# A change to a kernel

A Trainium2 kernel in raw Bass. Each change is traced through the code before it is run; then its result is given, and at the end why.

## The inputs

From the reference program:

~~~python
kernel_name = 'mk_seq_preln_d1_jaxref_r8_3473b1'
~~~

The reference program's inputs, by name, type and shape:

~~~text
L0_attn_tokens: float32 [16, 256, 128]
L0_attn_Wqg: float32 [128, 1280]
L0_attn_Wkv: float32 [128, 1280]
L0_attn_Wout: float32 [1024, 128]
L0_ffn_gate_kernel: float32 [128, 16]
L0_ffn_gate_bias: float32 [16]
L0_ffn_w_gate: float32 [16, 128, 64]
L0_ffn_w_up: float32 [16, 128, 64]
L0_ffn_w_down: float32 [16, 64, 128]
L0_ffn_sw_gate: float32 [128, 128]
L0_ffn_sw_up: float32 [128, 128]
L0_ffn_sw_down: float32 [128, 128]
~~~

## The kernel

This version passes the check below. Parts that the changes do not touch are left out, as marked.

~~~python
import math
from contextlib import ExitStack
import concourse.bass as bass
from concourse import mybir
F32 = mybir.dt.float32
F32R = mybir.dt.float32r
I32 = mybir.dt.int32
ALU = mybir.AluOpType
ACT = mybir.ActivationFunctionType
AX = mybir.AxisListType
P = 128
EPS_LN = 1e-5
# ... lines 13 to 17 left out
def kernel_body(nc, tokens, Wqg, Wkv, Wout, gate_kernel, gate_bias,
                               w_gate, w_up, w_down, sw_gate, sw_up, sw_down, out):
    B, N, D = tokens.shape
# ... lines 21 to 23 left out
    H = Wout.shape[0] // DV
    DK = Wqg.shape[1] // H - DV
# ... lines 26 to 28 left out
    NG = 4
# ... lines 30 to 35 left out
    SKIP = ("-", "skip", 0)
    FILL = [
# ... lines 38 to 40 left out
        [("F", "gu", 3), ("O", "rT", 0), ("P", "g", 2), ("F", "cD", 0), ("F", "gu", 4), ("O", "rB", 0), ("O", "rB", 1)],
        [("F", "gu", 5), ("L", "xT", 0), ("P", "g", 3), ("F", "gu", 6), ("O", "rB", 2), ("O", "rB", 3)],
        [("O", "y", 0), ("O", "y", 1)],
        [("L", "qk", 0), ("L", "qk", 1), ("L", "v", 0), ("F", "gu", 7)],
        [("L", "v", 1), ("F", "gu", 8), ("O", "x2T", 0), ("L", "v", 2), SKIP, SKIP],
    ]
    ENDS = {
        -2: [
            [("L", "xT", 0)], [("L", "qk", 0), ("L", "qk", 1), ("L", "v", 0)], [("L", "qs", 0), ("L", "kf", 0)],
            [("L", "v", 1), SKIP], [], [], [], [],
# ... lines 51 to 55 left out
        0: [
            [], [("P", "qk", 0), ("P", "qk", 1), ("A", "g", 1)], [("P", "v", 0), ("A", "g", 2), ("P", "v", 1)],
            [("P", "v", 2), ("A", "g", 3)], [("P", "v", 3), ("N", "ones", 0), ("L", "xT", 0)],
            [("N", "nT", 0), ("L", "qk", 0), ("L", "qk", 1)], [("P", "g", 0), ("L", "v", 0), ("P", "g", 1)],
            [("L", "v", 1), ("L", "v", 2), SKIP],
        ],
        1: [
            [("A", "g", 2), ("P", "v", 3), ("N", "ones", 0)], [("N", "nT", 0), ("A", "g", 3)], [("F", "gu", 0), ("P", "g", 0), ("P", "g", 1)],
            [("O", "rT", 0), ("P", "g", 2), ("O", "rB", 0), ("O", "rB", 1)],
            [("L", "xT", 0), ("P", "g", 3), ("O", "rB", 2), ("O", "rB", 3)], [("L", "qk", 0), ("O", "y", 0), ("O", "y", 1)], [("L", "qk", 1), ("L", "v", 0)],
            [("L", "v", 1), ("O", "x2T", 0), ("L", "v", 2)],
        ],
        B - 2: FILL[:4] + [[("F", "gu", 5), ("P", "g", 3), ("O", "rB", 2), ("O", "rB", 3)], FILL[5], [("F", "gu", 6), ("F", "gu", 7)],
                           [("F", "gu", 8), ("O", "x2T", 0), SKIP, SKIP, SKIP, SKIP]],
        B - 1: [
            [("F", "lg", 0), ("N", "ones", 0), ("D", "y2", 0)], [("N", "nT", 0), ("D", "y2", 1)],
            [("F", "gu", 0), ("F", "gu", 1), ("F", "gu", 2)], [("O", "rT", 0), ("F", "gu", 3), ("O", "rB", 0), ("O", "rB", 1)],
            [("F", "cD", 0), ("F", "gu", 4), ("F", "gu", 5), ("O", "rB", 2), ("O", "rB", 3)], [("O", "y", 0), ("O", "y", 1)],
            [("F", "gu", 6), ("F", "gu", 7)], [("F", "gu", 8), ("O", "x2T", 0), SKIP],
        ],
        B: [
            [("F", "lg", 0), ("N", "ones", 0), ("F", "gu", 0), ("N", "nT", 0), ("D", "y2", 0), ("F", "gu", 1), ("F", "gu", 2),
# ... lines 78 to 84 stand in the diff
             ("F", "gu", 6), ("F", "cT", 0), ("F", "w2", 0), ("F", "gu", 7), ("F", "cB", 0), ("F", "cB", 1), ("F", "gu", 8),
             ("F", "cB", 2), ("F", "w2", 1), ("F", "cB", 3), ("F", "w2", 2), ("F", "w2", 3), ("F", "w2", 4)],
        ] + [[]] * (SLOTS - 1),
        B + 2: [[]] * SLOTS,
    }
    def fill(s):
        return ENDS.get(s, FILL)
    def order(s):
        return [job for slot in fill(s) for job in slot]
    assert all(len(plan) == SLOTS and sum(len(slot) for slot in plan) % 4 == 0 for plan in (FILL, *ENDS.values()))
    OFFSET = {"L": 2, "P": 1, "N": 1, "A": 0, "O": -1, "F": -2, "D": -3}
    JOBS = {"xT": 1, "qk": 2, "qs": NP // 2, "kf": 1, "ks": NP // 2 - 1, "v": 4, "g": 4, "ones": 1, "nT": 1, "rT": 1, "rB": 4, "y": 2,
            "x2T": 1, "lg": 1, "gu": FC, "cD": 1, "cT": 1, "cB": 4, "y2": 2}
# ... lines 98 to 106 left out
    def stages(s):
        on = {k for k, d in OFFSET.items() if k != "N" and 0 <= s + d < B}
        return on | {"N"} if on & {"P", "O"} else on
    FIRST_STEP, LAST_STEP = -2, B + 2
    with ExitStack() as ctx:
        def sb(name, shape, dt=F32):
            return ctx.enter_context(nc.sbuf_tensor(name, shape, dt))
        def sem(name):
            return ctx.enter_context(nc.semaphore(name))
# ... lines 116 to 141 left out
        qk_rows = [nc.dram_tensor(f"qk_rows{q}", [2 * 2 * NP * 2 * DK, N], F32, kind="Internal").ap() for q in range(2)]
# ... lines 143 to 186 left out
        ps_s = [ctx.enter_context(nc.psum_tensor(f"ps_s{k}", [P, 512], F32)) for k in range(2)]
# ... lines 188 to 205 left out
        bank = {}
        def place_banks(s):
            bank.clear()
            for n, job in enumerate(order(s)):
                bank[job] = bank[job[1:]] = ps_f[n % 4]
        x_loaded, x_back = ([sem(f"{name}{q}") for q in range(2)] for name in ("x_loaded", "x_back"))
        w_loaded = [sem(f"w_loaded{k}") for k in range(4)]
        c_loaded = sem("c_loaded")
        out_stored = sem("out_stored")
        consts_pool, consts_dve = sem("consts_pool"), sem("consts_dve")
        w_hi, w_lo = sem("w_hi"), sem("w_lo")
# ... lines 217 to 228 stand in the diff
        ln2_ready, x2t_ready, x2h_ready = sem("ln2_ready"), sem("x2t_ready"), sem("x2h_ready")
        silu_done, c_ready = sem("silu_done"), sem("c_ready")
        c_stored, c_spread, it_scaled, ch_t = sem("c_stored"), sem("c_spread"), sem("it_scaled"), sem("ch_t")
        pool_gated = sem("pool_gated")
        ch_l, ch_p, ch_o, ch_n, ch_f = (sem(f"ch_{k}") for k in "lponf")
        ch_norms = sem("ch_norms")
        rstd_copied = sem("rstd_copied")
        block = ctx.enter_context(nc.Block())
        def run_flat(step):
            for s in range(FIRST_STEP, LAST_STEP + 1):
                place_banks(s)
                step(s, s % 2, stages(s), s)
        def wait(eng, semaphore, value):
            if not isinstance(value, int) or value > 0:
# ... lines 243 to 255 stand in the diff
        def _(sp):
            def load_x(b, q):
                sp.dma_start(x_in[q][:], tokens[b].rearrange("(t p) d -> p t d", p=P)).then_inc(x_loaded[q], 16)
            load_x(0, 0)
            sp.dma_start(big[:, 0:HK + HV], Wqg).then_inc(w_loaded[0], 16)
            sp.dma_start(big[:, HK + HV:2 * (HK + HV)], Wkv).then_inc(w_loaded[3], 16)
            load_x(1, 1)
            sp.dma_start(wout[:], Wout.rearrange("(c p) n -> p c n", p=P)).then_inc(c_loaded, 16)
            sp.dma_start(wdown[:, 0:EC, :], w_down.rearrange("(c e) m h -> (e m) c h", e=2)).then_inc(c_loaded, 16)
            sp.dma_start(wdown[:, EC, :], sw_down).then_inc(c_loaded, 16)
            sp.dma_start(wroute[:], gate_kernel).then_inc(c_loaded, 16)
            sp.dma_start(bias[:], gate_bias.rearrange("(a e) -> a e", a=1).broadcast_to([P, E])).then_inc(c_loaded, 16)
            def load_experts():
                base = 0
                for k, w, sw in ((1, w_gate, sw_gate), (2, w_up, sw_up)):
                    sp.dma_start(raw_experts[:, base:base + E * M].rearrange("p (e m) -> p e m", m=M),
                                 w.rearrange("e h m -> h e m")).then_inc(w_loaded[k], 16)
                    sp.dma_start(raw_experts[:, base + E * M:base + FC * P], sw).then_inc(w_loaded[k], 16)
                    base += FC * P
            def load_half(half, ready):
                rows = qk_rows[1].rearrange("(l a k e d) n -> l a e d k n", l=2, a=2, e=2, d=DK)
                for e in range(2):
                    for slot in range(4):
                        at = 64 * e + DK * slot
                        for a, l in enumerate((slot // 2, slot % 2)):
# ... lines 281 to 294 stand in the diff
                    for slot in range(4):
                        at = 64 * e + DK * slot
# ... lines 297 to 306 stand in the diff
                sp.dma_start(c_rows.rearrange("e (c n) -> (e c) n", n=N), ctr[:]).then_inc(c_stored, 16)
                sp.wait_ge(c_stored, 16 * b + 16)
                wait(sp, it_scaled, 4 * b)
                for e in range(2):
                    sp.dma_start(cb[64 * e:64 * e + 64, :, :].rearrange("p c n -> p (c n)"),
                                 c_rows[e:e + 1, :].broadcast_to([64, NP * N])).then_inc(c_spread, 16)
            def step(s, q, on, at):
                if "D" in on:
                    sp.wait_ge(read["y2"], (s - 2) * 2)
                    sp.dma_start(out[s - 3].rearrange("(t p) d -> p t d", p=P), o_sb[:])\
                      .then_inc(out_stored, 16)
                if "A" in on:
                    wait(sp, read["y"], 2 * (s - 1))
                    sp.dma_start(x_res[q][:], tokens[s].rearrange("(t p) d -> p t d", p=P)).then_inc(x_back[q], 16)
                if "F" in on and at < B:
                    spread_combine(s - 2)
                if "L" in on:
                    b = s + 2
                    if b + 2 < B:
                        sp.wait_ge(ln1_ready, b + 1)
                        load_x(b + 2, q)
                    if b > 0:
                        sp.wait_ge(read["qk"], 2 * b + 2)
                        store_qk(b, q)
                        sp.wait_ge(qk_stored[q], stores(b) * 16)
                        wait(sp, scores_done, 16 * (b - 1))
                        if b == 1:
                            load_half(0, qk_first)
# ... lines 335 to 341 stand in the diff
        @block.gpsimd
        def _(pool):
            n = [0]
            def built(ins):
                n[0] += 1
                ins.then_inc(consts_pool, 1)
                pool.wait_ge(consts_pool, n[0])
            built(pool.memset(minus_half[:], -0.5))
            built(pool.memset(ident[:], 0.0))
            built(pool.affine_select(out=ident[:], in_=ident[:], compare_op=ALU.not_equal, fill=1.0, base=0,
                                     pattern=[[-1, P]], channel_multiplier=1))
# ... lines 353 to 366 left out
                                         pattern=[[-32, 4], [-1, 8]], channel_multiplier=1))
                built(pool.memset(head16[:], 1.0))
                built(pool.affine_select(out=head16[:], in_=head16[:], compare_op=ALU.is_ge, fill=0.0, base=8 * DK,
                                         pattern=[[-DK, 32]], channel_multiplier=1))
                built(pool.affine_select(out=head16[:], in_=head16[:], compare_op=ALU.is_ge, fill=0.0, base=DK - 1 - 8 * DK,
                                         pattern=[[DK, 32]], channel_multiplier=-1))
            def select_table():
                built(pool.memset(selraw, 0.0))
                for row in (0, H, 64, 64 + H):
                    view = selraw.rearrange("k c (e m) -> k c e m", e=2)
                    built(pool.affine_select(out=view, in_=view, compare_op=ALU.not_equal, fill=1.0, base=-row,
# ... lines 378 to 384 stand in the diff
            def gate_up_copies(b):
                for j in range(FC):
                    if gated_by_pool(b, j):
                        part = activations(b)[:, chunk(b, j), :]
                        pool.wait_ge(read["gu"], FC * b + j + 1)
                        pool.tensor_tensor(part, part, cb[:, j % NP, :], ALU.mult).then_inc(pool_gated, 1)
            def scale_values(b, half, ts):
                pool.wait_ge(vs_ready, b + 1)
                pool.wait_ge(read["v"], 4 * b + 4)
                for t in ts:
                    view = v[b % 3][:, t, half * 512:(half + 1) * 512].rearrange("p (h d) -> p h d", d=DV)
                    scale = vs[:, t, half * NP:(half + 1) * NP]
                    pool.tensor_tensor(view, view, broadcast(scale, [P, NP, DV], 2), ALU.mult).then_inc(v_normed, 1)
            def step(s, q, on, at):
                if at in (B, B + 1):
                    gate_up_copies(s - 2)
                for k in range(SLOTS):
                    if "A" in on:
# ... lines 403 to 405 left out
                    if k == (0 if at < 0 else 1) and "L" in on:
# ... lines 407 to 409 left out
                        tables()
                    if (at, k) == (-1, 1):
                        select_table()
                        square(0, 0)
                        square(0, 1)
                    if "P" in on and k == (7 if at == 0 else 4):
                        scale_values(s + 1, 0, (0, 1))
                    if "A" in on and k in (0, 1):
                        scale_values(s, 1, (k,))
                    if k == 6 and "O" in on:
                        pool.wait_ge(ch_n, 3 * s)
# ... lines 421 to 427 stand in the diff
                            pool.tensor_tensor(part, part, cb[:, 2 * j:2 * j + 2, :], ALU.mult).then_inc(it_scaled, 1)
            run_flat(step)
        @block.tensor
        def _(pe):
            pe.wait_ge(consts_dve, 1)
            weights = {"qk": 2, "v": 3, "g": 4, "lg": 5, "y": 5, "y2": 5, "gu": 7}
            BUSY = {(-2, "xT", 0): 18, (-2, "qk", 0): 7, (-2, "qk", 1): 2, (-2, "v", 0): 5}
            def keep_busy(n):
                for _ in range(n):
                    pe.matmul(ps_s[0][:, 0:N], rt[:, 0:P], rt[:], start=True, stop=True)
            def three(dst, stat, mov):
                pe.matmul(dst, stat[0], mov[0], start=True, stop=False)
                pe.matmul(dst, stat[0], mov[1], start=False, stop=False)
                return pe.matmul(dst, stat[1], mov[0], start=False, stop=True)
            def filler(stage, kind, j, s, q, on, at):
# ... lines 443 to 460 left out
                elif kind in ("qs", "kf", "ks"):
# ... lines 462 to 465 left out
                    for c in range(2):
                        rows = slice((m + c) % NG * P, ((m + c) % NG + 1) * P)
                        for l in range(2):
                            last = pe.matmul(ps[:, c * N:(c + 1) * N], qk_spread[:, a, l, rows],
# ... lines 470 to 477 left out
                elif kind == "ones":
                    sums = []
                    if "O" in on:
# ... lines 481 to 483 left out
                    if "P" in on:
                        pe.wait_ge(qk_squared, 2 * (s + 1) + 2)
                        sums.append([(head16[:], qk_sq[:, c // 2, c % 2, :]) for c in range(4)])
                    for i, tiles in enumerate(sums):
                        for c, (which, squared) in enumerate(tiles):
                            last = pe.matmul(ps[32 * c:32 * c + 32, 0:N], which, squared,
# ... lines 490 to 506 left out
                elif kind == "rB":
# ... lines 508 to 510 left out
                    for c in range(2):
                        for e in range(2):
                            rows, pair = slice(64 * e, 64 * e + 64), 2 * (j - 1 + e) + c
                            last = pe.matmul(bank[(stage, kind, j - 1 + e)][:, c * N:(c + 1) * N], sel[rows, pair, :],
                                             rt[rows, :], start=True, stop=True)
# ... lines 516 to 532 left out
                elif kind == "x2T":
# ... lines 534 to 540 left out
                elif kind == "gu":
                    if j == 0:
                        pe.wait_ge(read["x2T"], b + 1)
# ... lines 544 to 548 left out
                        if b < BY_DMA:
                            if c < EC and c % 2 == 0:
                                pe.wait_ge(it_scaled, 4 * b + c // 2 + 1)
                            if c == EC:
                                pe.wait_ge(read["gu"], FC * b + FC)
                        elif c == EC:
                            pe.wait_ge(pool_gated, gated_so_far(b, FC - 1 if b == B - 2 else 0))
                        elif c % 2 == 0:
                            pe.wait_ge(read["cB"], 4 * nth("cB", b) + c // 2 + 1)
                        last = pe.matmul(ps[:, 0:D], activations(b)[:, c, tok[j]], wdown[:, c, :],
                                         start=(c == 0), stop=(c == FC - 1))
                last.then_inc(done[kind], 1)
# ... lines 561 to 567 stand in the diff
                    for t in range(T):
                        last = pe.matmul(ps_s[t][:, 0:D], it[:, c, t * P:(t + 1) * P], wdown[:, c, :],
                                         start=(c == EC), stop=(c == EC - 1))
                        if c == EC - 1:
                            last.then_inc(done["y2"], 1)
            def wait_for_bank(n, s, at):
                m, d = n - 4, 0
                while True:
                    if m < 0:
                        d -= 1
                        m += len(order(at + d))
                    stage, kind, j = order(at + d)[m]
                    if stage in stages(at + d) and kind != "w2":
                        break
                    if at + d < FIRST_STEP:
# ... lines 583 to 588 stand in the diff
                    pe.wait_ge(read["kf" if k == 0 else "ks"], max(1, k // 2))
# ... lines 590 to 600 stand in the diff
                                         start=True, stop=True)
                        if t == T - 1:
                            last.then_inc(scores_done, 1)
            def step(s, q, on, at):
                if at == FIRST_STEP + 1:
                    pe.wait_ge(consts_pool, 14)
                if at == 1:
                    pe.wait_ge(consts_dve, 3)
                n = 0
                for k in range(SLOTS):
                    for stage, kind, j in fill(at)[k]:
                        if kind == "w2":
                            last_rows(j)
                        elif stage in on:
# ... lines 615 to 618 left out
                            filler(stage, kind, j, s, q, on, at)
                        n += 1
                    if (at, k) == (-1, 0):
                        scores(0, 0, 0)
                    if k < SLOTS - 1:
                        if "A" in on:
                            scores(s, q, k + 1)
                    elif "A" in stages(at + 1) and at >= 0:
                        scores(s + 1, 1 - q, 0)
                    if "A" in on:
                        wait(pe, aw_done, 8 * s + k)
                        if k in (0, 4):
                            pe.wait_ge(v_normed, 4 * s + (2 if k == 0 else 4))
                        for t in range(T):
# ... lines 633 to 639 stand in the diff
                        last.then_inc(values_done, 1)
            run_flat(step)
        @block.scalar
        def _(act):
            act.wait_ge(consts_pool, 1)
            act.activation(carrier2[:], minus_half[0:1, 0:1], ACT.Silu)
            act.wait_ge(w_loaded[0], 16)
            gq = big[:, 0:HK + HV].rearrange("p (h c) -> p h c", h=H)
            kv = big[:, HK + HV:2 * (HK + HV)].rearrange("p (h c) -> p h c", h=H)
            def heads(w, c):
                return w.rearrange("p (h c) -> p h c", c=c)
            act.activation(heads(wqk[0][:, 0:HK], DK), gq[:, :, 0:DK], ACT.Copy).then_inc(w_hi, 1)
            def key_value_weights():
                act.wait_ge(w_loaded[3], 16)
                act.activation(heads(wqk[0][:, HK:2 * HK], DK), kv[:, :, 0:DK], ACT.Copy).then_inc(w_hi, 1)
                act.activation(heads(wv[0][:], DV), kv[:, :, DK:], ACT.Copy).then_inc(w_hi, 1)
            def gate_weights():
                act.activation(heads(wg[0][:], DV), gq[:, :, DK:], ACT.Copy).then_inc(w_hi, 1)
            def expert_weights():
                act.wait_ge(w_loaded[1], 32)
                act.activation(weg[0][:], raw_experts[:, 0:FC * P], ACT.Copy).then_inc(w_hi, 1)
                act.wait_ge(w_loaded[2], 32)
# ... lines 662 to 668 stand in the diff
                b = s + OFFSET[stage]
                dst = heads3[b % 3][:, 2 * j:2 * j + 2, :]
                act.wait_ge(read["g"], 4 * b + j + 1)
                act.activation(dst, dst, ACT.Tanh).then_inc(gate_ready, 1)
            def evacuate(stage, kind, j, s, q):
                b = s + OFFSET[stage]
                pq = 1 - q
                ps = bank[(stage, kind, j)]
                count = nth(kind, b) * JOBS[kind] + j + 1
                if kind == "xT":
                    wait(act, done["g"], 4 * (b - 1))
                    act.wait_ge(done[kind], count)
                    act.activation(xh[b % 2][:], ps[:, 0:N], ACT.Copy).then_inc(xh_ready, 1)
                elif kind == "qk":
                    whole = ps[:].rearrange("p (c n) -> p c n", n=N)
                    if not low_parts_alone(b):
                        wait(act, qk_stored[1 - b % 2], stores(b - 1) * 16)
# ... lines 686 to 688 left out
                    wait(act, done["ones"], b)
# ... lines 690 to 694 left out
                elif kind == "v":
                    if j == 0:
                        wait(act, values_done, 8 * (b - 2))
                    act.wait_ge(done[kind], count)
                    act.activation(v[b % 3][:, j // 2, (j % 2) * 512:(j % 2 + 1) * 512], ps[:], ACT.Copy)
                    wait(act, sums_done, 4 * b + j - 1)
                    act.activation(squares_at(j), ps[:], ACT.Square).then_inc(read[kind], 1)
                elif kind == "g":
                    if j == 0:
                        wait(act, done["y"], 2 * (b - 2))
                    act.wait_ge(done[kind], count)
                    dst = heads3[b % 3][:, 2 * j:2 * j + 2, :]
                    act.activation(dst, ps[:].rearrange("p (c n) -> p c n", n=N), ACT.Silu).then_inc(read[kind], 1)
# ... lines 708 to 710 left out
                elif kind in ("rT", "cT"):
                    spread, uses = (rt, "rB") if kind == "rT" else (ct, "cB")
                    wait(act, done[uses], 4 * nth(uses, b))
                    act.wait_ge(done[kind], count)
                    rows = slice(0, (6 if kind == "rT" else 2) * H)
                    act.activation(spread[rows, :], ps[rows, 0:N], ACT.Copy).then_inc(read[kind], 1)
                elif kind == "cD":
                    wait(act, c_stored, 16 * b)
                    act.wait_ge(done[kind], count)
                    act.activation(ctr[:], ps[0:E, 0:N], ACT.Copy).then_inc(read[kind], 1)
                elif kind == "x2T":
                    wait(act, done["gu"], FC * b)
# ... lines 723 to 728 left out
                elif kind == "gu":
                    if j == 0:
                        if b == B - 2:
                            wait(act, done["y"], 2 * b + 2)
                        else:
                            wait(act, done["y2"], 2 * min(b, B - 2))
                    act.wait_ge(done[kind], count)
                    act.activation(activations(b)[:, chunk(b, j), :], ps[:, 0:N], ACT.Silu).then_inc(silu_done, 1)
                    if gated_by_pool(b, j):
                        wait(act, pool_gated, gated_so_far(b, j) - NP)
                        act.activation(cb[:, j % NP, :], ps[:, N:2 * N], ACT.Copy).then_inc(read[kind], 1)
            def step(s, q, on, at):
                for k in range(SLOTS):
                    if "A" in on:
                        if (at, k) != (0, 0):
                            rectify(s, k)
                    if ("A" in on and k > 0) or ("O" in on and k == 0):
                        pair, b = (k - 1, s) if k > 0 else (NP - 1, s - 1)
                        if pair == 0:
                            if at == 0:
                                act.wait_ge(w_lo, 4)
                            else:
                                wait(act, done["ones"], s + 2)
                        act.wait_ge(values_done, 8 * b + pair + 1)
# ... lines 753 to 755 left out
                    for stage, kind, j in fill(at)[k]:
                        if stage in on and kind != "w2":
                            evacuate(stage, kind, j, s, q)
                            if kind == "g" and stage == "A":
# ... lines 760 to 765 left out
                        if (kind, j) == ("gu", 1 if at == B else 0) and "O" in on:
                            act.wait_ge(n_ready, s)
                            act.activation(nn[:], nn[:], ACT.Tanh).then_inc(tanh_n, 1)
                    for stage, kind, j in fill(at)[k - 1] if k > 0 else ():
                        if kind == "g" and stage in on and stage == "P":
# ... lines 771 to 773 left out
        def _(dve):
            class Chain:
                def __init__(self, semaphore, per, b):
                    self.semaphore, self.per, self.b, self.n = semaphore, per, b, 0
                def __call__(self, ins, apart=False):
                    self.n += 1
                    assert self.n <= self.per
                    ins.then_inc(self.semaphore, 1)
                    dve.wait_ge(self.semaphore, self.b * self.per + self.n)
# ... lines 783 to 786 left out
            def seed(link):
                m, y = ss[:], roots
                link(dve.tensor_single_scalar(y.bitcast(I32), m.bitcast(I32), 1, ALU.logical_shift_right))
                link(dve.tensor_scalar(y.bitcast(I32), y.bitcast(I32), -1.0, RSQRT_MAGIC, ALU.mult, ALU.add))
            def newton(link):
                m, y, t = ss[:], roots, half_m[:]
                link(dve.tensor_tensor(t, m, y, ALU.mult))
                link(dve.scalar_tensor_tensor(out=t, in0=t, scalar=-0.5, in1=y, op0=ALU.mult, op1=ALU.mult))
                link(dve.scalar_tensor_tensor(out=y, in0=t, scalar=1.5, in1=y, op0=ALU.add, op1=ALU.mult))
# ... lines 796 to 805 left out
            def normed_rows(which, x, mv, rstd, dst, ready):
# ... lines 807 to 810 left out
                for t in range(T):
                    last = dve.scalar_tensor_tensor(out=dst[:, t, :], in0=x[:, t, :], scalar=mv[:, t, 0:1],
                                                    in1=seen[:, t:t + 1].broadcast_to([P, D]),
                                                    op0=ALU.subtract, op1=ALU.mult)
# ... lines 815 to 854 left out
            def low_parts(j, b, stage="L"):
                ps = bank[(stage, "qk", j)]
                if low_parts_alone(b):
# ... lines 858 to 860 left out
                    else:
                        dve.wait_ge(qk_stored[1], 16)
# ... lines 863 to 869 left out
            def sums(j, b):
                t, half = divmod(j, 2)
# ... lines 872 to 888 left out
            def head_norms(link, b, c):
                c = c[:].rearrange("p t h -> p (t h)")
                link(dve.tensor_tensor(n_too, n2, rn2, ALU.mult))
                dve.tensor_tensor(nn[:], n_too, c, ALU.mult).then_inc(n_ready, 1)
                link(dve.scalar_tensor_tensor(out=bound, in0=c, scalar=INV_EPS, in1=rn2, op0=ALU.mult, op1=ALU.min))
# ... lines 894 to 897 left out
            def value_scales(link, b, c):
# ... lines 899 to 901 left out
                wait(dve, v_normed, 4 * b)
                dve.tensor_tensor(vs[:], rnv, rk2[:], ALU.mult).then_inc(vs_ready, 1)
            def head_scales(link, b):
                dve.wait_ge(tanh_n, b + 1)
                link(dve.tensor_tensor(scales, nn[:].rearrange("p (t h) -> p t h", t=T),
                                       bound.rearrange("p (t h) -> p t h", t=T), ALU.mult))
                both = broadcast(scales, [P, T, 2, H], 2)
                link(dve.tensor_copy(rs[:, :, 0::4, :].bitcast(F32R), both))
                dve.tensor_tensor(rs[:, :, 1::4, :], both, rs[:, :, 0::4, :], ALU.subtract).then_inc(r_ready, 1)
            def split(link, dst, src, ready):
                hi = dst[:, :, 0, :]
                link(dve.tensor_copy(hi.bitcast(F32R), src))
                dve.tensor_tensor(dst[:, :, 1, :], src, hi, ALU.subtract).then_inc(ready, 1)
            def route_scores(link, b):
                dve.wait_ge(read["lg"], b + 1)
                for dst in (sc_too, sc[:]):
                    last = dve.scalar_tensor_tensor(out=dst.rearrange("p (t e) -> p t e", t=T),
                                                    in0=th[:].rearrange("p (t e) -> p t e", t=T), scalar=0.5,
                                                    in1=broadcast(bias_too, [P, T, E], 1), op0=ALU.mult, op1=ALU.add)
# ... lines 921 to 928 left out
            def route_groups(link):
# ... lines 930 to 934 left out
                link(dve.tensor_tensor(eq, eq, broadcast(lower[:], [P, T, NG, NG], 1), ALU.mult))
                link(dve.tensor_tensor(gt[:], gt[:], eq, ALU.add))
                link(dve.tensor_reduce(rank[:].rearrange("p (t g) -> p t g", t=T), gt[:], AX.X, ALU.add))
                for t in range(T):
                    out = cand[:, t, 0:E].rearrange("p (g e) -> p g e", e=EG)
                    kept = broadcast(rank[:, t * NG:(t + 1) * NG], [P, NG, EG], 2)
                    last = dve.scalar_tensor_tensor(out=out, in0=kept, scalar=2.0, in1=s4[:, t * NG:(t + 1) * NG, :],
                                                    op0=ALU.is_lt, op1=ALU.mult)
                link(last)
            def route_experts(link, b):
# ... lines 945 to 956 left out
                if b < BY_DMA:
                    wait(dve, done["cD"], b)
                    for t in range(T):
                        last = dve.scalar_tensor_tensor(out=comb_rows[:, t, :].rearrange("p (e c) -> p c e", e=2),
                                                        in0=chosen[:, t, :].rearrange("p (c e) -> p c e", e=2), scalar=SCALE,
                                                        in1=broadcast(den[:, t:t + 1], [P, EC, 2], 2), op0=ALU.mult,
                                                        op1=ALU.mult)
                    last.then_inc(c_ready, 1)
                    return
                link(dve.scalar_tensor_tensor(out=comb, in0=chosen[:], scalar=SCALE,
                                              in1=broadcast(den, [P, T, E], 2), op0=ALU.mult, op1=ALU.mult))
                split(link, cs, comb, c_ready)
            def step(s, q, on, at):
                pq = 1 - q
                O, F = "O" in on, "F" in on
                b, fb = s - 1, s - 2
                if O:
# ... lines 974 to 976 left out
                def gate_up(cs):
                    for c in cs:
                        dve.wait_ge(silu_done, FC * fb + c + 1)
                        part = activations(fb)[:, chunk(fb, c), :]
                        dve.tensor_tensor(part, bank[("gu", c)][:, N:2 * N], part, ALU.mult).then_inc(read["gu"], 1)
                def scale_heads(js):
                    for j in js:
# ... lines 984 to 986 left out
                        dve.tensor_tensor(part, bank[("rB", j)][:].rearrange("p (c n) -> p c n", n=N), part, ALU.mult)\
                           .then_inc(read["rB"], 1)
                def scale_hidden(js):
                    for j in js:
# ... lines 991 to 996 left out
                        dve.tensor_tensor(part, bank[("cB", j)][:].rearrange("p (c n) -> p c n", n=N), part,
                                          ALU.mult).then_inc(read["cB"], 1)
                def output_rows(ts=(0, 1), stage="D"):
                    db = s + OFFSET[stage]
                    wait(dve, out_stored, 16 * db)
                    for t in ts:
                        ps = ps_s[t] if db == B - 1 else bank[(stage, "y2", t)]
                        dve.wait_ge(done["y2"], 2 * db + t + 1)
                        dve.tensor_tensor(o_sb[:, t, :], ps[:, 0:D], x1[db % 2][:, t, :], ALU.add).then_inc(read["y2"], 1)
                L_on, P_on = "L" in on, "P" in on
                if L_on:
                    link_l = Chain(ch_l, 3, s + 2)
                if P_on:
                    link_p = Chain(ch_p, P_OPS, s + 1)
                if O:
                    link_n = Chain(ch_n, 3, b)
                if P_on or O:
                    link_norms = Chain(ch_norms, NORM_OPS, s + 1)
                def gated_heads(k):
                    if ("A" in on and k > 0) or (O and k == 0):
                        pair, ab = (k - 1, s) if k > 0 else (NP - 1, b)
                        dve.wait_ge(a2_done, 8 * ab + pair + 1)
# ... lines 1019 to 1024 stand in the diff
                    if 2 < at < B:
                        gated_heads(1)
                    newton(link_norms)
                    newton(link_norms)
                def residual_row(t):
                    dve.wait_ge(done["y"], 2 * b + t + 1)
                    dve.tensor_tensor(x1[pq][:, t, :], bank[("y", t)][:, 0:D], x_res[pq][:, t, :], ALU.add)\
                       .then_inc(read["y"], 1)
                def second_norm():
                    wait(dve, done["lg"], b)
                    dve.wait_ge(rstd2_ready, b + 1)
                    normed_rows(2, x1[pq], mv2, rstd2, xn2, ln2_ready)
                def low_rows():
                    dve.wait_ge(x2h_ready, b + 1)
                    dve.tensor_tensor(x2l[:], bank[("x2T", 0)][:, 0:N], x2h[:].bitcast(F32), ALU.subtract)\
                       .then_inc(read["x2T"], 1)
# ... lines 1041 to 1086 left out
                def row_norms():
                    wait(dve, done["xT"], s + 2)
# ... lines 1089 to 1109 left out
                def second_step():
                    row_norms()
                    sums(2, 0)
                    head_sums(True, False, s)
                    dve.wait_ge(read["nT"], 1)
                    query_key_norms(link_p, rq2[pq])
                    sums(3, 0)
                    norms_start(link_norms, True, False, s)
                    newton(link_norms)
                    newton(link_norms)
                    newton(link_norms)
                    value_scales(link_p, 0, rq2[pq])
                    link_p.end()
                    rest(4, [w[:] for w in wg], gq[:, :, DK:], DV)
# ... lines 1124 to 1154 stand in the diff
                    dve.wait_ge(x_loaded[q], (s + 2 - q) * 8 + 16)
                    row_stats(link_l, x_in[q], st1, mv1, var1)
                    link_l.end()
                    route_bias()
                if at == FIRST_STEP:
                    return first_step()
                if at == FIRST_STEP + 1:
                    return second_step()
                if at == 0:
                    return first_heads()
                if at == B:
                    return last_heads()
                if at == B + 1:
                    return last_experts()
# ... lines 1169 to 1174 stand in the diff
                            sums(2, s + 1)
                        if L_on:
                            dve.wait_ge(x_loaded[q], (s + 2 - q) * 8 + 16)
                            row_stats(link_l, x_in[q], st1, mv1, var1)
                            link_l.end()
                        if F:
                            route_scores(link_f, fb)
                            route_groups(link_f)
                        if P_on:
                            sums(3, s + 1)
                        if "D" in on:
                            output_rows([0])
                    if k == 1:
                        if P_on or O:
                            head_sums(P_on, O, s)
# ... lines 1190 to 1192 left out
                        if O:
                            head_norms(link_o, b, rq2[pq])
                        if "D" in on:
                            output_rows([1])
                    if k == 2:
# ... lines 1198 to 1200 left out
                        if O:
# ... lines 1202 to 1220 left out
                    if k == 4:
                        if O:
# ... lines 1223 to 1228 left out
                    if k == 5:
                        if O:
# ... lines 1231 to 1238 left out
                        if O:
# ... lines 1240 to 1245 left out
                    if k == 6:
# ... lines 1247 to 1255 left out
                        if O:
# ... lines 1257 to 1259 left out
                    if k == 7:
# ... lines 1261 to 1265 left out
                        if O:
# ... lines 1267 to 1285 left out
~~~

## The check

Each version is built for the chip and then run in the instruction-level simulator with its race detector on. The run must end, and the outputs must be finite and agree with the reference within bounds. A version can fail by a data race, a semaphore race, a deadlock, NaN or inf, wrong values, a read of memory that it has not written, or a refusal by the build. The simulator fills memory that was never written with NaN and refuses most reads of bytes that still belong to an earlier tile.

## Change 1, to the kernel above

~~~diff
--- before.py
+++ after.py
@@ -78,7 +78,7 @@
              ("D", "y2", 1), ("F", "gu", 3), ("F", "gu", 4), ("O", "rT", 0), ("F", "gu", 5), ("O", "rB", 0), ("O", "rB", 1),
              ("F", "gu", 6), ("F", "cT", 0), ("O", "rB", 2), ("O", "rB", 3), ("F", "gu", 7), ("F", "cB", 0), ("O", "y", 0),
              ("F", "cB", 1), ("F", "cB", 2), ("O", "y", 1), ("F", "cB", 3), ("F", "gu", 8), ("F", "y2", 0), ("F", "y2", 1),
-             ("O", "x2T", 0), SKIP, SKIP, SKIP],
+             SKIP, SKIP, SKIP, ("O", "x2T", 0)],
         ] + [[]] * (SLOTS - 1),
         B + 1: [
             [("F", "lg", 0), ("F", "gu", 0), ("F", "gu", 1), ("F", "gu", 2), ("F", "gu", 3), ("F", "gu", 4), ("F", "gu", 5),
@@ -217,12 +217,12 @@
         done = {k: sem(f"{k}_done") for k in JOBS}
         read = {k: sem(f"{k}_read") for k in JOBS}
         scores_done, values_done = sem("scores_done"), sem("values_done")
-        relu_done, probs_done = sem("relu_done"), sem("probs_done")
+        relu_done, probs_done, direct_done = sem("relu_done"), sem("probs_done"), sem("direct_done")
         a2_done, aw_done = sem("a2_done"), sem("aw_done")
         ln1_ready, xh_ready, rstd1_ready, rstd2_ready = sem("ln1_ready"), sem("xh_ready"), sem("rstd1_ready"), sem("rstd2_ready")
         qk_squared = sem("qk_squared")
         high_copied, qk_first, qk_second = sem("high_copied"), sem("qk_first"), sem("qk_second")
-        qk_stored, qk_loaded = [sem(f"qk_stored{q}") for q in range(2)], [sem(f"qk_loaded{q}") for q in range(2)]
+        qk_stored, qk_loaded = [sem(f"qk_stored{q}") for q in range(2)], [[sem(f"qk_loaded{q}{g}") for g in range(2)] for q in range(2)]
         sums_done, vs_ready, v_normed = sem("sums_done"), sem("vs_ready"), sem("v_normed")
         gate_ready = sem("gate_ready")
         n_ready, tanh_n, r_ready = sem("n_ready"), sem("tanh_n"), sem("r_ready")
@@ -243,13 +243,17 @@
                 eng.wait_ge(semaphore, value)
         def broadcast(ap, shape, at):
             return ap.unsqueeze(at).broadcast_to(shape)
-        QK_LOADS, HALF_LOADS = 12 * 16, 16 * 16
+        QK_LOADS, HALF_LOADS = 6 * 16, 16 * 16
         def stores(b):
             return (b + 1) // 2
         def whole_loads(b):
             return b // 2
         def low_parts_alone(b):
             return b in (1, 2)
+        def alone(b, h):
+            return h % 2 == 1 and ((b == 0 and h > 1) or b == 1)
+        def by_two(b, h):
+            return 16 * b + h + 1 - sum(alone(c, g) for c in range(min(b, 1) + 1) for g in range(16 if c < b else h + 1))
         def squares_at(j):
             return sq[:, (j % 2) * 512:(j % 2 + 1) * 512]
         @block.sync
@@ -281,14 +285,22 @@
                             sp.dma_start(qkt[1][at:at + DK, a, NG * half:NG * half + NG, :].bitcast(F32),
                                          rows[l, a, e][:, NG * half:NG * half + NG, :]).then_inc(ready, 16)
             def store_qk(b, q):
-                wait(sp, qk_loaded[q], whole_loads(b - 2) * QK_LOADS)
+                for g in range(2):
+                    wait(sp, qk_loaded[q][g], whole_loads(b - 2) * QK_LOADS)
                 if b == 3:
                     sp.wait_ge(qk_first, HALF_LOADS)
                     sp.wait_ge(qk_second, HALF_LOADS)
                 rows = qk_rows[q].rearrange("(l p) n -> p l n", p=P)
                 sp.dma_start(rows, qk_parts[:].rearrange("p l a c n -> p (l a c) n").bitcast(F32))\
                   .then_inc(qk_stored[q], 16)
-            def load_qk(q):
+            def load_qk(b, q):
+                begun = [0]
+                def loaded(dma):
+                    dma.then_inc(qk_loaded[q][begun[0] // 2 % 2], 16)
+                    begun[0] += 1
+                    turn = begun[0] // 2
+                    if begun[0] % 2 == 0 and 2 <= turn < 6:
+                        sp.wait_ge(qk_loaded[q][turn % 2], (whole_loads(b) - 1) * QK_LOADS + 32 * (turn // 2))
                 rows = qk_rows[q].rearrange("(l a k e d) n -> l a e d k n", l=2, a=2, e=2, d=DK)
                 both = qk_rows[q].rearrange("(l m e d) n -> l e d m n", l=2, e=2, d=DK)
                 for e in range(2):
@@ -297,10 +309,10 @@
                         dst = qkt[q][at:at + DK, :, :, :].bitcast(F32)
                         lq, lk = slot // 2, slot % 2
                         if lq == lk:
-                            sp.dma_start(dst.rearrange("p a k n -> p (a k) n"), both[lq, e]).then_inc(qk_loaded[q], 16)
+                            loaded(sp.dma_start(dst.rearrange("p a k n -> p (a k) n"), both[lq, e]))
                         else:
-                            sp.dma_start(dst[:, 0], rows[lq, 0, e]).then_inc(qk_loaded[q], 16)
-                            sp.dma_start(dst[:, 1], rows[lk, 1, e]).then_inc(qk_loaded[q], 16)
+                            loaded(sp.dma_start(dst[:, 0], rows[lq, 0, e]))
+                            loaded(sp.dma_start(dst[:, 1], rows[lk, 1, e]))
             def spread_combine(b):
                 sp.wait_ge(read["cD"], b + 1)
                 wait(sp, c_spread, 32 * b)
@@ -335,7 +347,7 @@
                             load_half(1, qk_second)
                             load_experts()
                         else:
-                            load_qk(q)
+                            load_qk(b, q)
             for s in range(FIRST_STEP, LAST_STEP + 1):
                 step(s, s % 2, stages(s), s)
             sp.wait_ge(out_stored, 16 * B)
@@ -378,7 +390,9 @@
                                              pattern=[[-2, NP], [-1, 2], [0, DV]], channel_multiplier=1))
             def square(s, h):
                 wait(pool, values_done, 8 * s + (h - 4) // 2 + 1)
-                pool.wait_ge(relu_done, 16 * s + h + 1)
+                if alone(s, h):
+                    return
+                pool.wait_ge(relu_done, by_two(s, h))
                 pool.tensor_tensor(p[h % 4][:], r[h % 2][:], r[h % 2][:], ALU.mult).then_inc(probs_done, 1)
             def root(dst, src, ready):
                 pool.tensor_tensor(dst[:], src[:], minus_half[:].broadcast_to([P, T]), ALU.pow).then_inc(ready, 1)
@@ -421,7 +435,7 @@
                         root(rstd2, var2, rstd2_ready)
                     if "F" in on and at < B and k in (6, 7):
                         b = s - 2
-                        for j in ((0,), (1, 2, 3))[k - 6]:
+                        for j in (((0,), (1, 2, 3)) if at < B - 1 else ((), (0, 1, 2, 3)))[k - 6]:
                             pool.wait_ge(read["gu"], FC * b + 2 * j + 2)
                             pool.wait_ge(c_spread, 32 * b + 32)
                             part = it[:, 2 * j:2 * j + 2, :]
@@ -561,7 +575,7 @@
             def last_rows(i):
                 for c in ([EC], [0, 1], [2, 3], [4, 5], [6, 7])[i]:
                     if c == EC:
-                        pe.wait_ge(relu_done, 16 * B)
+                        pe.wait_ge(relu_done, by_two(B - 1, 15))
                         pe.wait_ge(pool_gated, gated_so_far(B - 1, 0))
                     elif c % 2 == 0:
                         pe.wait_ge(read["cB"], 4 * nth("cB", B - 1) + c // 2 + 1)
@@ -583,6 +597,13 @@
                         return
                     m -= 4
                 wait(pe, read[kind], nth(kind, s + d + OFFSET[stage]) * JOBS[kind] + j + 1)
+            def direct(b, h):
+                return sum(alone(c, g) for c in range(min(b, 1) + 1) for g in range(16 if c < b else h + 1))
+            def free(b, h, semaphore):
+                if alone(b, h):
+                    pe.wait_ge(direct_done, direct(b, h))
+                else:
+                    pe.wait_ge(semaphore, by_two(b, h))
             def scores(b, q, k):
                 if b == 0 and k % 2 == 0:
                     pe.wait_ge(read["qs"], k // 2 + 1)
@@ -590,11 +611,13 @@
                 elif b == 1 and k % NG == 0:
                     pe.wait_ge(qk_first if k == 0 else qk_second, HALF_LOADS)
                 elif b > 1 and k == 0:
-                    pe.wait_ge(qk_loaded[q], whole_loads(b) * QK_LOADS)
+                    for g in range(2):
+                        pe.wait_ge(qk_loaded[q][g], whole_loads(b) * QK_LOADS)
                 for t in range(T):
                     for e in range(2):
                         if t == 0:
-                            wait(pe, relu_done, 16 * b + 2 * k + e - 1)
+                            if 16 * b + 2 * k + e >= 2:
+                                free(*divmod(16 * b + 2 * k + e - 2, 16), relu_done)
                         rows = slice(64 * e, 64 * e + 64)
                         last = pe.matmul(ps_s[e][:, t * N:(t + 1) * N],
                                          qkt[q][rows, 1, k, t * P:(t + 1) * P], qkt[q][rows, 0, k, :],
@@ -633,7 +656,7 @@
                             for e in range(2):
                                 h = 2 * k + e
                                 if t == 0:
-                                    pe.wait_ge(probs_done, 16 * s + h + 1)
+                                    free(s, h, probs_done)
                                 last = pe.matmul(ps_a[64 * e:64 * e + 64, 0:N],
                                                  v[s % 3][:, t, h * DV:(h + 1) * DV], p[h % 4][:, t * N:(t + 1) * N],
                                                  start=(t == 0), stop=(t == T - 1))
@@ -662,7 +685,10 @@
                 act.activation(weu[0][:], raw_experts[:, FC * P:2 * FC * P], ACT.Copy).then_inc(w_hi, 1)
             def rectify(s, k):
                 for h in (2 * k, 2 * k + 1):
-                    wait(act, probs_done, 16 * s + h - 1)
+                    if alone(s, h):
+                        continue
+                    if 16 * s + h >= 2:
+                        act.wait_ge(probs_done, by_two(*divmod(16 * s + h - 2, 16)))
                     act.wait_ge(scores_done, 16 * s + h + 1)
                     act.activation(r[h % 2][:], ps_s[h % 2][:], ACT.Relu).then_inc(relu_done, 1)
             def gates(stage, j, s):
@@ -1019,6 +1045,13 @@
                         dve.wait_ge(gate_ready, 4 * ab + pair // 2 + 1)
                         part = heads3[ab % 3][:, pair, :]
                         dve.tensor_tensor(part, ps_a[:, 0:N], part, ALU.mult).then_inc(aw_done, 1)
+                def direct_square(k):
+                    h = 2 * k + 1
+                    if "A" in on and alone(s, h):
+                        wait(dve, values_done, 8 * s + (h - 4) // 2 + 1)
+                        dve.wait_ge(scores_done, 16 * s + h + 1)
+                        dve.scalar_tensor_tensor(out=p[h % 4][:], in0=ps_s[1][:], scalar=0.0, in1=ps_s[1][:],
+                                                 op0=ALU.max, op1=ALU.mult).then_inc(direct_done, 1)
                 def head_norm_roots():
                     norms_start(link_norms, P_on, O, s)
                     newton(link_norms)
@@ -1124,31 +1157,38 @@
                     low_x()
                 def first_heads():
                     later_stats()
+                    direct_square(1)
                     gated_heads(1)
                     low_parts(0, 1, "P")
                     low_parts(1, 1, "P")
+                    direct_square(2)
                     gated_heads(2)
                     sums(0, 1)
                     sums(1, 1)
+                    direct_square(3)
                     gated_heads(3)
                     sums(2, 1)
                     row_norms()
+                    direct_square(4)
                     gated_heads(4)
                     sums(3, 1)
                     low_x()
                     select_table()
+                    direct_square(5)
                     gated_heads(5)
                     head_sums(True, False, s)
                     low_parts(0, 2)
                     low_parts(1, 2)
                     norms_start(link_norms, True, False, s)
                     newton(link_norms)
+                    direct_square(6)
                     gated_heads(6)
                     newton(link_norms)
                     newton(link_norms)
                     value_scales(link_p, 1, rq2[pq])
                     link_p.end()
                     sums(0, 2)
+                    direct_square(7)
                     gated_heads(7)
                     sums(1, 2)
                 def later_stats():
@@ -1169,6 +1209,8 @@
                 if at == B + 2:
                     return
                 for k in range(SLOTS):
+                    if at == 1:
+                        direct_square(k)
                     if k == 0:
                         gated_heads(k)
                         if P_on:
~~~

### Trace

1. Hunks in order.
 - Plan for step `B`: `("O","x2T",0)` moves from index 28 to 31.
 - Semaphores: `direct_done` is new, and `qk_loaded[q]` becomes a pair.
 - Helpers: `QK_LOADS` becomes 96. `alone` and `by_two` are new.
 - SP: `store_qk` and `load_qk` use the pairs, with added waits.
 - Pool: `square` skips alone heads. The `it` scaling at `B-1` moves to slot 7.
 - PE: `last_rows`, `scores` and the value matmuls wait through `by_two` or `free`.
 - ACT: `rectify` skips alone heads.
 - DVE: `direct_square` reads `ps_s[1]` and writes `p[h % 4]`, called in `first_heads` and in step 1.

2. Index move at step `B`. Counting the plan gives `cB 3` at 24, `gu 8` at 25, F `y2` at 26 and 27, and `x2T` now at 31. The total is still 32, divisible by 4. The `x2T` bank changes from `ps_f[0]` to `ps_f[3]`. `wait_for_bank` for n=31 finds m=27, so PE waits for the read of F `y2 1`. Can that read stand behind `x2T` on DVE? The body of `last_heads` is left out, so its order cannot be settled. In step `B+1`, `lg` (n=0) skips 28 and waits for `cB 3`; `gu 2` (n=3) waits for `x2T`. Bank reuse is covered.

3. Counts. `alone(0,h)` holds for 3,5,...,15, seven heads. `alone(1,h)` holds for eight heads. `by_two(0,1)=2`, `by_two(0,3)=3`, `by_two(0,15)=9`, `by_two(1,15)=17`, `by_two(2,0)=18`. For b>=2 both earlier samples are counted whole, so 15 is subtracted. ACT increments `relu_done` and Pool increments `probs_done` only for the other heads, so the numbers match. `last_rows` waits for 16B-15, the new total for B>=3.

4. Loads. Each e issues 1+2+2+1=6 DMAs, 12 in all. Pairs alternate g=0,1,0,1,0,1, so each semaphore gets six times 16, or 96.
 - After DMA 4, `turn`=2: g0 must reach base+32, and exactly two g0 DMAs have been issued.
 - After DMA 6: g1 at base+32, with two issued.
 - After DMA 8: g0 at base+64, with four issued.
 - After DMA 10: g1 at base+64, with four issued.
 Could another DMA's partial increments meet a wait? The Trainium skill page on DMA says DMAs in flight sharing a semaphore can fill an intermediate count; here each value needs every DMA issued so far on that semaphore. Base is 0 for b=2 and 3, and 96 for b=4. `store_qk` at b=4 waits for 96 on both. PE waits for both finals. This closes.

5. Scores bank. For (0,5), `free(0,3,relu_done)` waits `direct_done`>=1, the read of `ps_s[1]` for head 3. For (0,3) the wait is `relu_done`>=2, head 1 read by ACT. For (1,1) it is `direct(0,15)=7`. For (2,1) it is `direct(1,15)=15`. Each reader of `ps_s[1]` finishes before PE writes again, and DVE waits `scores_done` 16s+h+1. No PSUM collision appears.

6. `r` reuse. ACT for (0,2) waits `by_two(0,0)=1`. For (2,1) it waits `by_two(1,15)=17`, later than the last read of `r[1]`, at (0,1). Closed by `act.wait_ge(probs_done, ...)`.

7. `p` reuse. Direct (0,3) is the first writer of `p[3]`. Direct (0,5) waits `values_done`>=1, covering head 1. Direct (1,1) waits 8-2+1=7, covering head 13. Direct (1,3) waits 8, covering head 15. Pool at (2,1) waits 16-2+1=15, covering head 13 of sample 1. PE reads alone heads only after `free` has waited for `direct_done`. Ordered.

8. Deadlock in `first_heads`. PE slot k-1 issues fillers, then `scores(s,k)`, then the values of pair k-1. `direct_square(k)` needs only scores k, while the following `gated_heads(k)` needs values k-1, later on PE. The `values_done` threshold is pair k-2. The added wait therefore demands less than its neighbour. Scores (1,0) needs `direct_done`=7, given by `direct_square(7)` before `gated_heads(7)`. No cycle.

9. Step 1. `direct_square(0)` needs scores (1,0), which PE issues in step 0 slot 7 before values (0,7). Later `direct_square(k)` needs the fillers of slot k-1. Whether DVE serves all of those before its own slot k lies in omitted slot bodies. The printed lines give no cycle.

10. Pool move. At `B-1` the loop takes `()` at slot 6 and `(0,1,2,3)` at slot 7. All four `it_scaled` increments remain; `read["gu"]` up to 8 and `c_spread` are still awaited. PE consumes this `it` in step `B`. No product is lost.

11. Operands of `direct_square`: `in0=ps_s[1][:]`, `scalar=0.0`, `in1=ps_s[1][:]`, with `op0=max` and `op1=mult`. `ps_s` comes from `nc.psum_tensor`, so both tensor inputs are PSUM. Is that legal on VectorE? The Trainium skill page on PSUM says a VectorE instruction may take at most one tensor input from PSUM; given two, the chip reads the second as zeros and reports no error. The exemptions are pointer scalars and the match-value pairs. This instruction is neither. Being the same address twice is not an exemption either.

12. Consequence by that rule: the product is max(score,0)*0, so finite scores give p=0 for head 3 of sample 0 onward, 15 heads in all. Values are finite. The attention output of these heads vanishes where it should be `relu(score)**2 @ v`, and the gated product in `heads3` feeds the output projection. The previous path read PSUM once through ACT `Relu` into `r`, and Pool squared from SBUF. Other printed DVE instructions with a PSUM input, such as `residual_row`, pair it with an SBUF input.

13. Weighing. The semaphores, DMA counts and buffer reuse close. The step-`B` `x2T` bank wait rests on unseen DVE order and gives no demonstrated fault. The double PSUM input is met on every schedule in sample 0. The stated behaviour is silent zeros, so wrong values are forecast ahead of a build refusal. The main uncertainty is whether the simulator models that limit; if not, the remaining traced lines favour a pass.

Verdict before the run: it gives wrong values (chance of passing: 42 in 100).

### Result

The version was refused by the build.

~~~text
AssertionError: scalar_tensor_tensor: in0 and in1 cannot both be in PSUM; an instruction reads at most one non-scalar input from PSUM (copy one to SBUF first)
  line 240, in run_flat: step(s, s % 2, stages(s), s)
  line 1204, in step: return first_heads()
  line 1160, in first_heads: direct_square(1)
  line 1053, in direct_square: dve.scalar_tensor_tensor(out=p[h % 4][:], in0=ps_s[1][:], scalar=0.0, in1=ps_s[1][:],
~~~

## Why change 1 failed

Another version passed the same check. Against the failing version (the hunks that bear on the fault; 3 others are left out):

~~~diff
--- before.py
+++ after.py
@@ -254,6 +254,13 @@
             return h % 2 == 1 and ((b == 0 and h > 1) or b == 1)
         def by_two(b, h):
             return 16 * b + h + 1 - sum(alone(c, g) for c in range(min(b, 1) + 1) for g in range(16 if c < b else h + 1))
+        def by_vector(b, h):
+            return sum(alone(c, g) for c in range(min(b, 1) + 1) for g in range(16 if c < b else h + 1))
+        def squared(eng, b, h):
+            if alone(b, h):
+                eng.wait_ge(direct_done, by_vector(b, h))
+            else:
+                eng.wait_ge(probs_done, by_two(b, h))
         def squares_at(j):
             return sq[:, (j % 2) * 512:(j % 2 + 1) * 512]
         @block.sync
@@ -392,7 +399,7 @@
                 wait(pool, values_done, 8 * s + (h - 4) // 2 + 1)
                 if alone(s, h):
                     return
-                pool.wait_ge(relu_done, by_two(s, h))
+                pool.wait_ge(relu_done, 16 * s + h + 1)
                 pool.tensor_tensor(p[h % 4][:], r[h % 2][:], r[h % 2][:], ALU.mult).then_inc(probs_done, 1)
             def root(dst, src, ready):
                 pool.tensor_tensor(dst[:], src[:], minus_half[:].broadcast_to([P, T]), ALU.pow).then_inc(ready, 1)
@@ -575,7 +582,7 @@
             def last_rows(i):
                 for c in ([EC], [0, 1], [2, 3], [4, 5], [6, 7])[i]:
                     if c == EC:
-                        pe.wait_ge(relu_done, by_two(B - 1, 15))
+                        pe.wait_ge(relu_done, 16 * B)
                         pe.wait_ge(pool_gated, gated_so_far(B - 1, 0))
                     elif c % 2 == 0:
                         pe.wait_ge(read["cB"], 4 * nth("cB", B - 1) + c // 2 + 1)
@@ -616,8 +616,9 @@
                 for t in range(T):
                     for e in range(2):
                         if t == 0:
-                            if 16 * b + 2 * k + e >= 2:
-                                free(*divmod(16 * b + 2 * k + e - 2, 16), relu_done)
+                            wait(pe, relu_done, 16 * b + 2 * k + e - 1)
+                            if 16 * b + 2 * k + e >= 2 and alone(*divmod(16 * b + 2 * k + e - 2, 16)):
+                                squared(pe, *divmod(16 * b + 2 * k + e - 2, 16))
                         rows = slice(64 * e, 64 * e + 64)
                         last = pe.matmul(ps_s[e][:, t * N:(t + 1) * N],
                                          qkt[q][rows, 1, k, t * P:(t + 1) * P], qkt[q][rows, 0, k, :],
@@ -685,10 +686,8 @@
                 act.activation(weu[0][:], raw_experts[:, FC * P:2 * FC * P], ACT.Copy).then_inc(w_hi, 1)
             def rectify(s, k):
                 for h in (2 * k, 2 * k + 1):
-                    if alone(s, h):
-                        continue
                     if 16 * s + h >= 2:
-                        act.wait_ge(probs_done, by_two(*divmod(16 * s + h - 2, 16)))
+                        squared(act, *divmod(16 * s + h - 2, 16))
                     act.wait_ge(scores_done, 16 * s + h + 1)
                     act.activation(r[h % 2][:], ps_s[h % 2][:], ACT.Relu).then_inc(relu_done, 1)
             def gates(stage, j, s):
@@ -1049,9 +1048,8 @@
                     h = 2 * k + 1
                     if "A" in on and alone(s, h):
                         wait(dve, values_done, 8 * s + (h - 4) // 2 + 1)
-                        dve.wait_ge(scores_done, 16 * s + h + 1)
-                        dve.scalar_tensor_tensor(out=p[h % 4][:], in0=ps_s[1][:], scalar=0.0, in1=ps_s[1][:],
-                                                 op0=ALU.max, op1=ALU.mult).then_inc(direct_done, 1)
+                        dve.wait_ge(relu_done, 16 * s + h + 1)
+                        dve.tensor_tensor(p[h % 4][:], ps_s[1][:], r[1][:], ALU.mult).then_inc(direct_done, 1)
                 def head_norm_roots():
                     norms_start(link_norms, P_on, O, s)
                     newton(link_norms)
~~~

The failing line is in `direct_square`: `dve.scalar_tensor_tensor(out=p[h % 4][:], in0=ps_s[1][:], scalar=0.0, in1=ps_s[1][:]`. `ps_s` is made with `nc.psum_tensor`, so both non-scalar inputs are in PSUM; naming the same address twice does not make them one input. The rule is in the message, at most one non-scalar PSUM input, and the Trainium skill page on PSUM gives the same limit.

Tracing reaches it at step 0. `first_heads` calls `direct_square(1)`, so h=3. `alone(0, 3)` is true because b is 0 and h is odd and above 1, so the instruction is built and the assertion fires. No later call is reached.

The repair cures it. `dve.tensor_tensor(p[h % 4][:], ps_s[1][:], r[1][:], ALU.mult)` has one PSUM input, and max(x,0)·x is unchanged. `rectify` no longer skips alone heads, so ACT writes `r[1]`, and DVE waits `relu_done` at `16 * s + h + 1`. The full `relu_done` counts return in `square`, `last_rows` and `scores`. `squared(act, ...)` holds ACT's rewrite of `r` until its reader is done, and `squared(pe, ...)` holds the score bank for DVE.

On a chip. The build refuses this version, so no program exists and nothing reaches a chip.

The trace in hindsight. Step 11 found the real cause and quoted it correctly. Steps 12 and 13 went wrong. Step 12 carried the product "max(score,0)*0" through to `heads3`, and step 13 set "wrong values are forecast ahead of a build refusal". Both assumed, without checking, that an operand combination the page calls illegal would reach execution.

The check as printed lists refusal by the build as a failure of its own and says each version is built before it is run. Both operands have a memory space fixed in the printed code, so nothing has to be simulated to see the violation. A statement of what an illegal instruction computes does not say that a builder emits it. Step 13 also left weight on a pass in case the simulator ignored the limit, which never came into play.

Recounting the rest gives the same numbers: `by_two(1,15)` is 17, `direct(1,15)` is 15, each `qk_loaded` semaphore gets 96, and `x2T` moves from index 28 to 31. No second fault was named.

To carry over. When a Vector operation is moved to read scores straight from PSUM, check the memory of each non-scalar input; two in PSUM, even the same tensor twice, is, the match-value pairs apart, an operand violation to forecast as a build refusal before reasoning about values.
